# A change to a kernel

A Trainium2 kernel in raw Bass. Each change is traced through the code before it is run; then its result is given, and at the end why.

## The inputs

From the reference program:

~~~python
kernel_name = 'mk_hybrid_d2_jaxref_r8_94bdb5'
~~~

The reference program's inputs, by name, type and shape:

~~~text
L0_attn_a_x: float32 [16, 512, 128]
L0_attn_a_WQ: float32 [128, 128]
L0_attn_a_bQ: float32 [128]
L0_attn_a_WK: float32 [128, 128]
L0_attn_a_bK: float32 [128]
L0_attn_a_WV: float32 [128, 128]
L0_attn_a_bV: float32 [128]
L0_attn_a_WO: float32 [128, 128]
L0_attn_a_bO: float32 [128]
L0_attn_a_rel_pos_table: float32 [511, 16]
L0_attn_b_in_proj_w: float32 [512, 128]
L0_attn_b_conv_w: float32 [256, 4]
L0_attn_b_conv_b: float32 [256]
L0_attn_b_x_proj_w: float32 [40, 256]
L0_attn_b_dt_proj_w: float32 [256, 8]
L0_attn_b_dt_proj_b: float32 [256]
L0_attn_b_A_log: float32 [256, 16]
L0_attn_b_Dp: float32 [256]
L0_attn_b_out_proj_w: float32 [128, 256]
L0_ffn_wf: float32 [128, 128]
L0_ffn_uf: float32 [128, 128]
L0_ffn_bf: float32 [128]
L0_ffn_wi: float32 [128, 128]
L0_ffn_ui: float32 [128, 128]
L0_ffn_bi: float32 [128]
L0_ffn_wc: float32 [128, 128]
L0_ffn_uc: float32 [128, 128]
L0_ffn_bc: float32 [128]
L0_ffn_wo: float32 [128, 128]
L0_ffn_uo: float32 [128, 128]
L0_ffn_bo: float32 [128]
L0_ffn_in_c: float32 [128]
L1_attn_a_Wq: float32 [128, 128]
L1_attn_a_bq: float32 [128]
L1_attn_a_Wl: float32 [128, 32]
L1_attn_a_bl: float32 [32]
L1_attn_a_Wk: float32 [32, 128]
L1_attn_a_bk: float32 [128]
L1_attn_a_Wv: float32 [32, 128]
L1_attn_a_bv: float32 [128]
L1_attn_a_Wo: float32 [128, 128]
L1_attn_a_bo: float32 [128]
L1_attn_b_Wq: float32 [128, 128]
L1_attn_b_Wk: float32 [128, 128]
L1_attn_b_Wv: float32 [128, 128]
L1_attn_b_Wo: float32 [128, 128]
L1_ffn_router_w: float32 [8, 128]
L1_ffn_expert_w1: float32 [8, 512, 128]
L1_ffn_expert_w2: float32 [8, 128, 512]
~~~

## The kernel

This version passes the check below. Parts that the changes do not touch are left out, as marked.

~~~python
import itertools
from contextlib import ExitStack
import concourse.bass as bass
from concourse import mybir
F32 = mybir.dt.float32
BF16 = mybir.dt.bfloat16
I32 = mybir.dt.int32
ds = bass.ds
ALU = mybir.AluOpType
ACT = mybir.ActivationFunctionType
X = mybir.AxisListType.X
P = 128
NB = 16
T = 512
NTOK = NB * T
HEADS, DK = 16, 8
# ... lines 17 to 38 left out
    def sem(self, name):
        self.sems.append(self.nc.alloc_semaphore(self.prefix + name))
        return self.sems[-1]
# ... lines 42 to 204 left out
def layer_norm(core, x, xn, w):
    AHEAD = 2
# ... lines 207 to 229 left out
def recurrent_ffn(core, x, xn, w, bias):
    H = T // 2
    G = 3
    with core.phase() as ph:
# ... lines 234 to 291 left out
        def _(dve):
# ... lines 293 to 298 left out
            with dve.Fori(0, NB) as t:
                for h in range(2):
# ... lines 301 to 303 left out
                    dve.tensor_tensor(kept[:, h], gate[:, h * G], ch, ALU.mult).then_inc(partial, 1)
# ... lines 305 to 308 left out
                    dve.tensor_tensor(ch, kept[:, h], added[:, h], ALU.add).then_inc(c_ready, 1)
# ... lines 310 to 312 left out
            with dve.Fori(0, NB // 2) as i:
                for u in range(2):
                    dve.wait_ge(wo_ready, 2 * i + u + 1)
                    dve.wait_ge(h_ready, 2 * i + u + 1)
                    dve.tensor_tensor(pre[:, u], from_c[:, :], out_ps[:, u], ALU.add).then_inc(pre_ready, 1)
# ... lines 318 to 343 left out
class Routing:
# ... lines 345 to 355 left out
        self.rows = ph.sb("rows", [P, RING_ROWS, TOPK, QT, ROW])
# ... lines 357 to 365 left out
        self.best, self.slot = ph.sb("best", [P, TOPK, QT]), ph.sb("slot", [P, TOPK, QT])
# ... lines 367 to 423 left out
        both = [P, TOPK, QT, E]
# ... lines 425 to 434 left out
    def scale_logits(self, eng, m):
        eng.wait_ge(self.rstd_ready, m + 1)
        eng.tensor_tensor(self.logits[:, :, :], self.raw[:, :, P:WIDE],
                          self.rstd[:, :].unsqueeze(2).to_broadcast([P, QT, E]), ALU.mult).then_inc(self.logits_ready, 1)
    def scale_rows(self, eng, m):
# ... lines 440 to 443 left out
        for r in range(TOPK):
            eng.tensor_tensor(self.rows[:, u, r, :, 0:P], self.raw[:, :, 0:P], by, ALU.mult).then_inc(self.raw_read, 1)
        eng.tensor_copy(self.rows[:, u, :, :, P + 1].bitcast(I32), self.tables["home"][:, :, QT * m:QT * m + QT]
                        ).then_inc(self.rows_ready, 1)
    def parts(self, eng, m):
# ... lines 449 to 451 left out
        eng.tensor_scalar(self.part_log[:, 0], self.norm_log[:, :], -1.0, None, ALU.mult).then_inc(self.parts_ready, 1)
    def locate(self, eng, then, m):
# ... lines 454 to 460 left out
        both = [P, TOPK, QT, E]
# ... lines 462 to 464 left out
        eng.tensor_copy(self.index[:, u], self.slot[:, :, :]).then_inc(self.located, 1)
        eng.wait_ge(self.part_ready, m + 1)
        eng.wait_ge(self.rows_ready, m + 1)
        eng.tensor_copy(self.rows[:, u, :, :, P], self.part[:, :, :]).then_inc(self.marked, 1)
    def scatter(self, pool, m, at, to):
# ... lines 470 to 474 left out
        for k in range(at, to):
            r, t = k // QT, k % QT
            pool.indirect_dma_start(self.rows_dram, bass.IndirectOffsetOnAxis(self.index[:, u, r, t:t + 1], 0),
                                    self.rows[:, u, r, t, :], None).then_inc(self.sent[u], 16)
# ... lines 479 to 510 left out
        then(dve.tensor_tensor_scan(out=upto[:, :], data0=self.tables["ones"][:, 0:E], data1=number[:, :], initial=0.0,
                                    op0=ALU.mult, op1=ALU.add))
# ... lines 513 to 530 left out
def run_tiles(core, rows_dram, back_dram, w_dram, ident, plan):
    RAW, WB, YB = 8, 4, 3
    with core.phase() as ph:
# ... lines 534 to 616 left out
        def _(act):
# ... lines 618 to 622 left out
            def bend(j):
                for k in range(BANKS):
                    act.wait_ge(hid_mm, BANKS * j + k + 1)
                    if k == 0 and j >= 2:
                        act.wait_ge(out_mm, j - 1)
                    act.activation(hidden[:, j % 2, k * HB:(k + 1) * HB].rearrange("p f r -> p (f r)"),
                                   hid_ps[:, j % HB, k], ACT.Gelu).then_inc(gelu, 1)
# ... lines 630 to 638 left out
        def _(dve):
            def weigh(j):
# ... lines 641 to 643 left out
                dve.tensor_tensor(y[:, j % YB], out_ps[:, j % 2, 0:R].rearrange("p (c d) -> p c d", c=C),
                                  raw[:, j % RAW, :, P:P + 1].to_broadcast([P, C, P]), ALU.mult).then_inc(weighed, 1)
# ... lines 646 to 659 left out
    S = 2
    with core.phase() as ph:
        back = ph.sb("back", [P, D, 4, TOPK, P])
        pair = ph.sb("pair", [P, S, 4, P])
# ... lines 664 to 705 left out
PLACES = len(Q_PARTS)
ROWS = PLACES * DK
SHIFT_ROWS = 2
MASKED = -1e30
LOWEST = -3e38
def project(core, x, stacks, v_dram, w, first_loads=None):
    latent, rotary = "wl" in w, "cos" in w
    C = 32 if latent else P
    PB, XB = 3, 4
    SIDES = 2 if rotary else 1
    VB = 1 if rotary else 2
    with core.phase() as ph:
        xn = ph.sb("xn", [P, XB, T])
# ... lines 719 to 743 left out
        def _(pe):
            def sides(n):
                pe.wait_ge(norm.normed, n + 1)
                if latent:
                    if n >= 1:
                        pe.wait_ge(lat_read, n)
                    pe.matmul(lat_ps[0:C, :], w["wl"], xn[:, n % XB], start=True, stop=True).then_inc(lat_mm, 1)
# ... lines 751 to 823 left out
        def _(dve):
            def rotated(n, s):
# ... lines 826 to 828 left out
                dve.tensor_tensor(by_cos[:, s], w["cos"], side_ps[:, s, 0], ALU.mult).then_inc(side_read, 1)
                dve.tensor_tensor(by_sin[:, s], w["sin"], side_ps[:, s, 1], ALU.mult).then_inc(side_read, 1)
# ... lines 831 to 836 left out
            def v_of(n):
                buffer_stored(dve, n)
                dve.wait_ge(v_mm, n + 1)
                dve.tensor_tensor(v_sb[:, n % PB].rearrange("p c d -> p (c d)"), w["bv"], v_ps[:, n % VB], ALU.add
# ... lines 841 to 863 left out
        def _(pool):
            def whole_of(n):
                for s in range(2):
# ... lines 867 to 869 left out
                    pool.tensor_tensor(whole[:, s, n % 2], by_cos[:, s], by_sin[:, s], ALU.add
# ... lines 871 to 882 left out
        def _(sp):
            def store(n, u):
                for first, count in STEPS:
                    for s in range(2):
                        dst = stacks[s][n, :, first:first + count]
# ... lines 888 to 890 left out
                sp.dma_start(v_dram[n].rearrange("p c g d -> p (c g d)"), v_sb[:, u].rearrange("p c d -> p (c d)")
# ... lines 892 to 901 left out
def attend(core, x, stacks, v_dram, shift_dram, w, scale, causal, bias=None, routed=None):
    AHEAD = 2
    if causal:
# ... lines 905 to 909 left out
        misc_at = dict(MT=1, OT=3, WO=5, BT=5, RA=5, RB=5)
    else:
# ... lines 912 to 914 left out
        misc_at = dict(MT=1, OT=3, WO=6, BT=7, RA=6, RB=6)
    NTILE = len(tiles)
    tile_width = [sum(width for _, width, _, _ in tile) for tile in tiles]
    tile_at = [sum(tile_width[:i]) for i in range(NTILE)]
    place = {c: tile_at[i] + at for i, tile in enumerate(tiles) for at, _, c, _ in tile}
    RING = 3
    USES_OF_GROUP = 4 * NTILE
    UNROLL = 1 if USES_OF_GROUP % RING == 0 else RING
    FROM, TO = (3 if routed else UNROLL), NB - 1
    GROUPS = 4 * NB
    HALF = P // 2
    BY_DVE, BY_POOL, LATE = set(), set(), None
    EXP_ORDER = list(itertools.product(range(2), range(NTILE)))
# ... lines 928 to 933 stand in the diff
    def dve_no(group, pair, i, r):
        return 2 * len(BY_DVE) * group + 2 * sorted(BY_DVE).index((pair, i)) + r + 1
    def pool_no(group, pair, i, r):
        return 2 * len(BY_POOL) * group + 2 * sorted(BY_POOL).index((pair, i)) + r + 1
    TURNS = [(0, 1)] if causal else [(0,), (1,)]
    def bank(v, g, pair, i, r):
        return (USES_OF_GROUP * (4 * v + g) + 2 * NTILE * pair + 2 * i + r) % RING
    with core.phase() as ph:
        s_q, s_k = ph.sb("s_q", [P, 2, 2, T], BF16), ph.sb("s_k", [P, 2, 2, T], BF16)
        t_q, t_k = ph.sb("t_q", [P, 2, 2, T], BF16), ph.sb("t_k", [P, 2, 2, T], BF16)
        v_raw, v_st = ph.sb("v_raw", [P, 2, 4, 4, DK]), ph.sb("v_st", [P, 2, 4, 4, 32])
        probs = ph.sb("probs", [P, 2, 4, sum(tile_width)])
        row_max = ph.sb("row_max", [P, 2, 2, 2, 4])
        shift = ph.sb("shift", [16, 2, SHIFT_ROWS, P], BF16)
        o_sb = ph.sb("o_sb", [P, T])
        inv = ph.sb("inv", [P, 4, 2 * 4])
        o_n = ph.sb("o_n", [P, 4, HEADS, DK])
# ... lines 951 to 956 stand in the diff
        s_loaded = [ph.sem(f"s_loaded{u}") for u in range(2)]
        t_loaded = [ph.sem(f"t_loaded{u}") for u in range(2)]
        v_loaded = [ph.sem(f"v_loaded{u}") for u in range(2)]
        m_stored = [ph.sem(f"m_stored{u}") for u in range(2)]
        s_mm = ph.sem("s_mm")
        s_read = ph.sem("s_read")
# ... lines 963 to 995 left out
        def exists(b, k):
            return not isinstance(b, int) or 4 * b + k < GROUPS
# ... lines 998 to 1000 left out
        def _(sp):
            def heads_of(src, bb, g, r):
                return src[ds(bb, 1), 4 * DK * g:4 * DK * (g + 1)
                           ].rearrange("a (q r d) i t -> r (a d i) q t", q=2, r=2)[r]
            def load_s(b, k):
                bb, g = spread(b, k)
                for dst, src in ((s_q, stacks[0]), (s_k, stacks[1])):
                    for r in range(2):
                        sp.dma_start(dst[HALF * r:HALF * r + ROWS, g % 2], heads_of(src, bb, g, r)
                                     ).then_inc(s_loaded[g % 2], 16)
            def load_t(no, b, k):
                bb, g = spread(b, k)
                for dst, src in ((t_q, stacks[0]), (t_k, stacks[1])):
                    for r in range(2):
                        sp.dma_start(dst[HALF * r:HALF * r + ROWS, g % 2], heads_of(src, bb, g, r)
                                     ).then_inc(t_loaded[g % 2], 16)
                store_m(no, b, k)
                sp.wait_ge(m_stored[g % 2], 16 * (2 * bb + g // 2) + 16)
                for r in range(2):
                    at = HALF * r + ROWS
                    sp.dma_start(t_q[at:at + SHIFT_ROWS, g % 2].rearrange("r q (c t) -> r (q c) t", c=4),
                                 shift_dram[ds(bb, 1), 4 * g + 2 * r:4 * g + 2 * r + 2
                                            ].rearrange("a q c r t -> (a r) (q c) t")).then_inc(t_loaded[g % 2], 16)
                if not (isinstance(bb, int) and 4 * bb + g < 2):
                    sp.wait_ge(v_ready, 4 * bb + g + 1)
                sp.dma_start(v_raw[:, g % 2].rearrange("p c j d -> p c (j d)"),
                             v_dram[ds(bb, 1), :, :, g].rearrange("a p c d -> (a p) c d")
                             ).then_inc(v_loaded[g % 2], 16)
            def store_m(no, b, k):
                bb, g = spread(b, k)
# ... lines 1031 to 1036 stand in the diff
            load_s(0, 2)
            sp.wait_ge(zeroed, 3)
            load_t(PREPARED, 0, 0)
            def step(b, g):
                n = 4 * b + g
                if exists(b, g + 3):
                    sp.wait_ge(s_mm, USES_OF_GROUP * (n + 1) + USES_OF_GROUP)
                    load_s(b, g + 3)
                if exists(b, g + 1):
                    if not (isinstance(b, int) and n == 0):
                        sp.wait_ge(t_mm, USES_OF_GROUP * n)
# ... lines 1048 to 1060 left out
            if rt:
                rt.fill_tails(sp)
            for u in range(2):
                sp.wait_ge(s_loaded[u], 64 * (GROUPS // 2))
                sp.wait_ge(t_loaded[u], 96 * (GROUPS // 2))
                sp.wait_ge(v_loaded[u], 16 * (GROUPS // 2))
# ... lines 1067 to 1072 stand in the diff
            for two in range(2):
                at = 2 * DK * two + DK
                pool.memset(v_st[:, two, :, :, at:at + 1], 1.0).then_inc(zeroed, 1)
            pool.wait_ge(zeroed, 4)
            pool.sem_inc(v_ready, 2)
            def values(b, g):
                n = 4 * b + g
                pool.wait_ge(v_loaded[g % 2], 16 * (2 * b + g // 2) + 16)
# ... lines 1081 to 1086 stand in the diff
                    j = 2 * pair + r
                    pool.wait_ge(t_copied, pool_no(4 * b + g, pair, i, r))
                    tile = probs[:, g % 2, j, tile_at[i]:tile_at[i] + width]
                    pool.tensor_tensor(tile, tile, bias["t_whole"][:, 4 * g + j, first - c * P:first - c * P + width],
                                       ALU.add).then_inc(t_biased, 1)
            if not rt:
# ... lines 1093 to 1099 left out
            def then(ins):
                no[0] += 1
                ins.then_inc(rt.pool_step, 1)
                pool.wait_ge(rt.pool_step, no[0])
            def stage_x(m, added, read):
                pool.wait_ge(misc_read, added + 1)
# ... lines 1106 to 1127 stand in the diff
                    rt.parts(pool, b - 2)
            rt.locate(pool, then, NB - 3)
            rt.scatter(pool, NB - 3, 0, 8)
            rt.scatter(pool, NB - 2, 0, 8)
            rt.scatter(pool, NB - 1, 0, 8)
            for u in range(RING_ROWS):
                pool.wait_ge(rt.sent[u], 16 * TOPK * QT * (NB // RING_ROWS))
        @block.tensor
        def _(pe):
            pe.sem_inc(pv_mm, 2)
            pe.wait_ge(zeroed, 4)
            def scores_s(b, v, k, pair, i, r):
                bb, g = spread(b, k)
                if pair == 0 and i == 0 and r == 0:
                    pe.wait_ge(s_loaded[g % 2], 64 * (2 * bb + g // 2) + 64)
# ... lines 1143 to 1148 stand in the diff
                mm.then_inc(s_mm, 1)
            def t_bank_free(b, g, pair, i, r):
                back = 2 * NTILE * pair + 2 * i + r - RING
                group = 4 * b + g
                if back < 0:
                    if isinstance(group, int) and group == 0:
                        return
                    back, group = back + USES_OF_GROUP, group - 1
                pair_was, i_was, r_was = back // (2 * NTILE), back % (2 * NTILE) // 2, back % 2
                if (pair_was, i_was) in BY_DVE:
                    pe.wait_ge(biased, dve_no(group, pair_was, i_was, r_was))
                elif (pair_was, i_was) in BY_POOL:
                    pe.wait_ge(t_copied, pool_no(group, pair_was, i_was, r_was))
                else:
                    pe.wait_ge(expd, exp_no(group, pair_was, i_was, r_was))
            def scores_t(b, v, g, pair, i, heads):
                if pair == 0 and i == 0 and 0 in heads:
                    pe.wait_ge(t_loaded[g % 2], 96 * (2 * b + g // 2) + 96)
                banks = [bank(v, g, pair, i, r) for r in range(2)]
                for r in heads:
                    t_bank_free(b, g, pair, i, r)
                for piece, (at, width, c, first) in enumerate(tiles[i]):
                    last = piece == len(tiles[i]) - 1
                    masked = causal and bias is None and first == c * P
                    parts = 3 if bias is not None and (pair, i) not in BY_DVE | BY_POOL else 0
                    out = [t_ps[:, banks[r], at:at + width] for r in range(2)]
                    for r in heads:
                        rows = slice(HALF * r, HALF * r + ROWS + SHIFT_ROWS)
                        mm = pe.matmul(out[r], t_k[rows, g % 2, pair, c * P:(c + 1) * P],
                                       t_q[rows, g % 2, pair, first:first + width],
# ... lines 1179 to 1181 left out
                    for q in range(parts):
                        for k in range(2):
                            for r in heads:
                                rows = slice(HALF * r, HALF * r + HALF)
                                done = q == 2 and k == 1
                                mm = pe.matmul(out[r], bias["flip"][rows, k],
                                               bias["t"][q][rows, k, 2 * g + pair, first - c * P:first - c * P + width],
# ... lines 1189 to 1191 left out
                    for k in range(2 if masked else 0):
                        for r in heads:
                            rows = slice(HALF * r, HALF * r + HALF)
                            mm = pe.matmul(out[r][:, 0:P], w["ident16"][rows, k], w["mask_t"][rows, k],
# ... lines 1196 to 1198 left out
            def pv(b, k, c, at, to):
                n, g = 4 * b + k, k % 4
                if bias is None and causal and c < 3:
                    pe.wait_ge(expd, exp_no(n, 1, c, 1))
                if not causal and c == 0:
                    pe.wait_ge(expd, USES_OF_GROUP * (n + 1))
                if bias is not None and c < 2:
                    pe.wait_ge(expd, min(max(exp_no(n, pair, c, 1) for pair in range(2)), USES_OF_GROUP * GROUPS + 2))
# ... lines 1207 to 1212 left out
                first = c * P if causal else 0
# ... lines 1214 to 1222 left out
            def mt(no, b, k):
                bb, g = spread(b, k)
                if not (isinstance(no, int) and no == 0):
                    use(no)
                pe.wait_ge(s_read, RING + USES_OF_GROUP * (4 * bb + g) + USES_OF_GROUP)
# ... lines 1228 to 1240 left out
            def wo(no):
                use(no)
                pe.matmul(misc[:, :], w["wo"], o_cat[:, :], start=True, stop=True).then_inc(misc_mm, 1)
# ... lines 1244 to 1256 left out
            def step(b, v, g):
                started = 4 * b + g if isinstance(b, int) else 99
                for pair, i in itertools.product(range(2), range(NTILE)):
# ... lines 1260 to 1267 left out
                    if at == misc_at["MT"] and exists(b, g + 1):
# ... lines 1269 to 1271 left out
                    if at == misc_at["WO"] and g == 2 and started >= 4:
                        wo(use_no(b, g, "WO"))
# ... lines 1274 to 1296 left out
            if rt:
                pe.wait_ge(s_read, RING + USES_OF_GROUP * GROUPS)
                rt.count(pe, s_ps[:, 0], NB - 2).then_inc(late_mm, 1)
            ot(end_use("OT3"), NB - 1, 3)
            bt(end_use("BT"))
            wo(end_use("WO"))
# ... lines 1303 to 1308 left out
        def _(act):
# ... lines 1310 to 1327 left out
            def take_late_counts(m):
                act.wait_ge(late_mm, 1)
                act.wait_ge(rt.located, m)
                act.activation(rt.counts[:, :, :, :].rearrange("p k t e -> p (k t e)"),
                               s_ps[:, 0, COUNTS_AT:COUNTS_AT + 2 * QT * E], ACT.Copy).then_inc(rt.counted, 1)
# ... lines 1333 to 1358 left out
                act.wait_ge(misc_mm, 1)
                act.activation(rt.turn_w[:, P:WIDE], misc[:, 0:E], ACT.Copy).then_inc(misc_read, 1)
            def evacuate(b, k, before):
                act.wait_ge(pv_mm, 2 + 4 * b + k + 1)
                if before is not None:
                    act.wait_ge(misc_mm, before + 1)
# ... lines 1365 to 1370 stand in the diff
                        act.wait_ge(t_biased, pool_no(group, pair, i, r))
                    else:
                        act.wait_ge(biased, dve_no(group, pair, i, r))
                    exps = probs[:, group % 2, 2 * pair + r, tile_at[i]:tile_at[i] + tile_width[i]]
                    act.activation(exps, exps, ACT.Exp, scale=scale).then_inc(expd, 1)
# ... lines 1376 to 1381 left out
            def step(b, v, g):
                started = 4 * b + g if isinstance(b, int) else 99
                for pair, i, r in itertools.product(range(2), range(NTILE), range(2)):
                    first = pair == 0 and i == 0 and r == 0
                    if first and causal:
                        evacuate_due(b, g, started)
                    if not (BY_POOL and (pair, i) in BY_DVE):
                        act.wait_ge(t_mm, USES_OF_GROUP * (4 * b + g) + 2 * NTILE * pair + 2 * i + r + 1)
                    if first:
                        act.wait_ge(pv_mm, 4 * b + g + 1)
                    exps = probs[:, g % 2, 2 * pair + r, tile_at[i]:tile_at[i] + tile_width[i]]
                    tile = t_ps[:, bank(v, g, pair, i, r), 0:tile_width[i]]
                    if (pair, i) in BY_POOL:
# ... lines 1395 to 1400 stand in the diff
                        if (pair, i) == (0, 2):
                            exp_added(4 * b + g, 0, 0)
                        if (pair, i) == (1, 1):
                            exp_added(4 * b + g, 0, 1)
                            exp_added(4 * b + g, 1, 0)
                    if first and not causal:
                        evacuate_due(b, g, started)
                    at = NTILE * pair + i
# ... lines 1409 to 1438 left out
            if BY_POOL:
                exp_added(GROUPS - 1, 1, 1)
# ... lines 1441 to 1468 left out
        def _(dve):
            dve.sem_inc(s_read, RING)
            def maxima(b, v, k, pair, i):
                bb, g = spread(b, k)
                for r in range(2):
                    dve.wait_ge(s_mm, USES_OF_GROUP * (4 * bb + g) + 2 * NTILE * pair + 2 * i + r + 1)
                    if causal:
                        dve.sem_inc(s_seen, 1)
                    for at, width, c in s_tiles[i]:
# ... lines 1478 to 1484 stand in the diff
                                                            ALU.add, ALU.max, found)
                        else:
                            read = dve.tensor_reduce(found, scores, X, ALU.max)
                    read.then_inc(s_read, 1)
            def add_bias(b, v, g, pair, i):
                (_, width, c, first), = tiles[i]
                for r in range(2):
                    j = 2 * pair + r
                    dve.wait_ge(t_mm, USES_OF_GROUP * (4 * b + g) + 2 * NTILE * pair + 2 * i + r + 1)
                    if (pair, i) == min(BY_DVE) and r == 0:
                        dve.wait_ge(pv_mm, 4 * b + g + 1)
                    dve.tensor_tensor(probs[:, g % 2, j, tile_at[i]:tile_at[i] + width],
                                      t_ps[:, bank(v, g, pair, i, r), 0:width],
                                      bias["t_whole"][:, 4 * g + j, first - c * P:first - c * P + width], ALU.add
                                      ).then_inc(biased, 1)
            def shift_high(no, b, k):
                bb, g = spread(b, k)
                n = 4 * bb + g
                dve.wait_ge(misc_mm, no + 1)
                if not (isinstance(n, int) and n < 2):
                    dve.wait_ge(m_stored[g % 2], 16 * (2 * bb + g // 2))
                dve.tensor_scalar(shift[:, g % 2, 0], misc[0:16, 0:P], -1.0, None, ALU.mult).then_inc(shift_ready, 1)
            def shift_low(b, k):
                bb, g = spread(b, k)
                dve.wait_ge(shift_ready, 4 * bb + g + 1)
                dve.scalar_tensor_tensor(shift[:, g % 2, 1], misc[0:16, 0:P], -1.0, shift[:, g % 2, 0],
                                         ALU.mult, ALU.subtract).then_inc(misc_read, 1)
# ... lines 1512 to 1514 left out
            def divide(b, k):
                half = k // 2
                dve.wait_ge(inverted, 2 * b + half + 1)
                dve.tensor_tensor(o_n[:, :, 8 * half:8 * half + 8, :], by_head(misc)[:, :, :, 0:DK],
                                  inv[:, :, :].unsqueeze(3).to_broadcast([P, 4, 8, DK]), ALU.mult
                                  ).then_inc(misc_read, 1)
            def by_head(bank):
                return bank[:, :].rearrange("p (c m d) -> p c m d", c=4, m=8)
# ... lines 1523 to 1525 left out
            def add(no, b):
                dve.wait_ge(misc_mm, no + 1)
                dve.scalar_tensor_tensor(tok(x, b), misc[:, :], w["bo"], tok(x, b), ALU.add, ALU.add
                                         ).then_inc(misc_read, 1)
            for k in range(2):
                for pair, i in itertools.product(range(2), range(NTILE)):
# ... lines 1532 to 1535 left out
            def step(b, v, g):
                started = 4 * b + g if isinstance(b, int) else 99
                for pair, i in itertools.product(range(2), range(NTILE)):
                    at = NTILE * pair + i
                    if (pair, i) in BY_DVE:
                        add_bias(b, v, g, pair, i)
                    if exists(b, g + AHEAD):
                        maxima(b, v, g + AHEAD, pair, i)
                    if at == misc_at["MT"] and exists(b, g + 1):
                        shift_high(use_no(b, g, "MT"), b, g + 1)
                    if at == misc_at["MT"] + 1 and exists(b, g + 1):
# ... lines 1547 to 1551 left out
                    if at == misc_at["WO"] and g == 2 and started >= 4:
                        add(use_no(b, g, "WO"), b - 1)
# ... lines 1554 to 1581 left out
            add(end_use("WO"), NB - 1)
# ... lines 1583 to 1590 left out
STATE, RANK, TAPS = 16, 8, 4
# ... lines 1592 to 1602 left out
def relative_bias(core, whole_dram, t_whole, s_bias, flip16, windows, s_windows):
    with core.phase() as ph:
# ... lines 1605 to 1609 left out
        s_mm, s_copied = ph.sem("s_mm"), ph.sem("s_copied")
# ... lines 1611 to 1621 left out
        def _(pe):
            def s_turn(head):
                if head >= 4:
                    pe.wait_ge(s_copied, head - 3)
                pe.matmul(s_turned[:, head % 4], flip16, s_bias[:, head], start=True, stop=True).then_inc(s_mm, 1)
# ... lines 1627 to 1646 left out
        def _(dve):
            dve.tensor_copy(flip[:, :], flip16).then_inc(flip_ready, 1)
            for head in range(HEADS):
                dve.wait_ge(s_mm, head + 1)
                dve.tensor_copy(s_bias[:, head], s_turned[:, head % 4]).then_inc(s_copied, 1)
def mamba_in(core, xn, mamba_dram, c_dram, rows_dram, w):
    OB = 3
    with core.phase() as ph:
# ... lines 1655 to 1676 left out
        def _(pe):
            def x_in(n):
                if n >= 1:
                    pe.wait_ge(x_taken, 4 * n)
                for h in range(2):
                    pe.matmul(x_ps[:, h], w["in_w"][:, h], tok(xn, n), start=True, stop=True).then_inc(x_mm, 1)
            def z_in(n):
                if n >= 1:
                    pe.wait_ge(z_taken, 2 * n)
                for h in range(2):
                    pe.matmul(z_ps[:, h], w["in_w"][:, 2 + h], tok(xn, n), start=True, stop=True).then_inc(z_mm, 1)
# ... lines 1688 to 1754 left out
        def _(dve):
            dve.memset(late[:, :, 0:TAPS - 1], 0.0).then_inc(padded, 1)
            def taps(n, h):
                dve.wait_ge(x_taken, 4 * n + 2 * h + 2)
                for k in range(TAPS - 1):
                    if k:
                        dve.wait_ge(tapped, 6 * n + 3 * h + k)
                    dve.scalar_tensor_tensor(conv[:, h, (k + 1) % 2], late[:, h, k:k + T],
                                             w["conv_w"][:, h, k:k + 1], conv[:, h, k % 2],
                                             ALU.mult, ALU.add).then_inc(tapped, 1)
# ... lines 1765 to 1808 left out
def mamba_scan(core, x, mamba_dram, c_dram, rows_dram, w):
# ... lines 1810 to 1824 left out
    with core.phase() as ph:
# ... lines 1826 to 1828 left out
        small = ph.sb("small", [P, 2, T])
        log1 = ph.sb("log1", [P, 2, T])
        lost = ph.sb("lost", [P, 2, T])
        above = ph.sb("above", [P, 2, T])
        dt, dtx = ph.sb("dt", [P, 2, 2, T]), ph.sb("dtx", [P, 2, 2, T])
        b_sb = ph.sb("b_sb", [P, RB, T])
        room = w["room"].rearrange("p (n t) -> p n t", t=T)
# ... lines 1836 to 2013 left out
        def _(act):
# ... lines 2015 to 2017 left out
            def magnitude(b, u, h):
                act.wait_ge(step_loaded[u], 16 * (b // 2) + 16 if isinstance(b, int) else 8 * (b - u) + 16)
                act.activation(small[:, h], inp[:, u, 4 + h], ACT.Abs).then_inc(soft, 1)
            def decayed(b, h):
                act.wait_ge(soft, 1 + 6 * b + 3 * h + 1)
                act.activation(small[:, h], small[:, h], ACT.Exp, scale=-1.0).then_inc(soft, 1)
            def rounded(b, h):
                act.wait_ge(soft, 1 + 6 * b + 3 * h + 2)
                act.activation(lost[:, h], small[:, h], ACT.Identity, bias=w["one"]).then_inc(back, 1)
# ... lines 2027 to 2030 left out
            def positive(b, u, h):
                act.activation(above[:, h], inp[:, u, 4 + h], ACT.Relu).then_inc(above_ready, 1)
            def logarithm(b, h):
                act.wait_ge(soft, 1 + 6 * b + 3 * h + 2)
                act.activation(log1[:, h], small[:, h], ACT.Ln, bias=w["one"]).then_inc(soft, 1)
# ... lines 2036 to 2093 left out
        def _(pool):
            def scale_input(b, u, h):
# ... lines 2096 to 2098 left out
                pool.tensor_tensor(dtx[:, u, h], dt[:, u, h], inp[:, u, h], ALU.mult).then_inc(dtx_ready, 1)
# ... lines 2100 to 2135 left out
        def _(dve):
# ... lines 2137 to 2140 left out
            dve.tensor_scalar(rate[:, :, :], rate[:, :, :], -1.0, None, ALU.mult).then_inc(rate_ready, 1)
            dve.memset(da[:, :, T:T + 1], 0.0).then_inc(rate_ready, 1)
            for h in range(2):
                dve.tensor_scalar(skip_w[:, h], w["ident"], w["d"][:, h:h + 1], None, ALU.mult).then_inc(skip_ready, 1)
# ... lines 2145 to 2152 left out
            def scan(b, n, first):
# ... lines 2154 to 2157 left out
                dve.tensor_tensor_scan(out=state[:, n % RS], data0=da[:, n % RA], data1=dbx[:, n % R], initial=0.0,
                                       op0=ALU.mult, op1=ALU.add).then_inc(scanned, 1)
            def times_c(b, u, n):
# ... lines 2161 to 2164 left out
                dve.tensor_tensor(by_half(prod[:, prod_slot(u, n)]), by_half(state[:, n % RS]),
                                  c_ps[:, :].unsqueeze(1).to_broadcast([P, 2, T]), ALU.mult).then_inc(prod_ready, 1)
            def gate(b, u):
                for h in range(2):
                    dve.wait_ge(acc_mm, 2 * RP + 2 * D * b + 2 * D - 1 + h)
                    dve.wait_ge(out_mm, b + 1)
                    dve.tensor_tensor(gated[:, h], y_ps[:, h], inp[:, u, 2 + h], ALU.mult).then_inc(gated_ready, 1)
# ... lines 2172 to 2191 left out
SMALL = ("centre", "mean_mat", "eps", "ffn_w", "ffn_bias", "router", "l0_w", "l0_b", "mla_w", "mla_b", "rot_w",
         "latent_w", "latent_b", "latent_kv", "in_w", "conv_w", "conv_b", "x_w", "dt_w", "dt_b", "a_log", "d", "out_w", "one", "mask_row") + SMALL16
def program(nc, a, out, phases=PHASES):
    with ExitStack() as ctx:
        core = Core(nc, ctx)
        def sb(name, shape, dt=F32):
            return ctx.enter_context(nc.sbuf_tensor(name, shape, dt))
        x, xn = sb("x", [P, NTOK]), sb("xn", [P, NTOK])
        small = {}
        loads = []
        for name in SMALL:
            small[name] = sb("c_" + name, list(a[name].shape), BF16 if name in SMALL16 else F32)
            loads.append((small[name].ap(), a[name]))
# ... lines 2205 to 2208 left out
        stacks = [nc.dram_tensor(f"stack_{s}", [NB, P, PLACES, T], BF16).ap() for s in "qk"]
        shift_dram = nc.dram_tensor("shifts", [NB, HEADS, 4, SHIFT_ROWS, P], BF16).ap()
        v_dram = nc.dram_tensor("values", [NB, P, 4, 4, 32], F32).ap()
        masks = {name: small[name][:, :, :] for name in ("ident16", "mask_t")}
        masks["mask_row"] = small["mask_row"][:, :]
        masks["one"] = small["one"][:, 0:1]
# ... lines 2215 to 2217 left out
        masks["ident"] = ident[:, :]
        norm_w = dict(centre=small["centre"][:, :], mean_mat=small["mean_mat"][:, :], eps=small["eps"][:, 0:1])
        rows_dram = nc.dram_tensor("routed_rows", [EMPTY + SPARE * R, ROW], F32).ap()
        back_dram = nc.dram_tensor("weighed_rows", [TOPK * NTOK + FILLS * R, P], F32).ap()
        plan = xn[:, NTOK // 2:NTOK // 2 + 2 * TILES].bitcast(I32).rearrange("p (k j) -> p k j", k=2)
        def routing(empty_now):
            return small["router"][:, :], a, norm_w, rows_dram, plan, xn, empty_now
        for name in phases:
            if name == "norm":
                layer_norm(core, x, xn, norm_w)
            elif name == "ffn0":
                recurrent_ffn(core, x, xn, small["ffn_w"], small["ffn_bias"])
            elif name == "ffn1":
                run_tiles(core, rows_dram, back_dram, a["w12"], ident, plan)
                add_back(core, x, back_dram, ident)
            elif name == "mamba":
                mw = {k: small[k] for k in ("in_w", "conv_w", "conv_b", "x_w", "dt_w", "dt_b", "out_w", "d")}
                mamba_in(core, xn, mamba_dram, c_dram, bc_rows_dram, mw)
                mw.update(a_log=small["a_log"][:, :, :], ident=ident[:, :], one=small["one"][:, 0:1])
                select = xn[0:3 * STATE, :].bitcast(BF16)[:, 0:STATE * P].rearrange("p (s c) -> p s c", c=P)
                mw.update(select=select, select_dram=a["select"], room=xn[:, STATE * P // 2:])
                mamba_scan(core, x, mamba_dram, c_dram, bc_rows_dram, mw)
            elif name == "attn_a0":
                lb = small["l0_b"]
                with core.phase() as ph:
# ... lines 2243 to 2245 left out
                    t_whole = xn[:, :].rearrange("p (h t) -> p h t", h=HEADS)
                    t_bias = [parts[:, j] for j in range(3)]
                    with core.phase() as inner:
                        bv = inner.sb("bv", [P, 4 * P])
                        load_once(core, [(bv[:, :], a["l0_bv"])])
                        lw = small["l0_w"]
                        project(core, x, stacks, v_dram,
                                dict(norm_w, wq=lw[:, 0], wk=lw[:, 1], wv=lw[:, 2], bq=lb[:, 0:1], bk=lb[:, 1:2], bv=bv[:, :]),
                                lambda sp: load_windows(sp, rel_dram, t_bias, s_bias, windows, s_windows))
                    relative_bias(core, whole_dram, t_whole, s_bias, small["flip"][:, :], windows, s_windows)
                    attend(core, x, stacks, v_dram, shift_dram, dict(masks, wo=small["l0_w"][:, 3], bo=lb[:, 2:3]),
                           DK ** -0.5, causal=True,
                           bias=dict(flip=small["flip16"][:, :, :], t=t_bias, t_whole=t_whole, s=s_bias))
            elif name == "attn_a1":
                lw, mb = small["latent_w"], small["mla_b"]
                with core.phase() as ph:
                    bv = ph.sb("bv", [P, 4 * P])
                    load_once(core, [(bv[:, :], a["mla_bv"])])
                    project(core, x, stacks, v_dram, dict(
# ... lines 2265 to 2271 stand in the diff
                    bv, cos, sin = ph.sb("bv", [P, 4 * P]), ph.sb("cos", [P, T]), ph.sb("sin", [P, T])
                    turned = ph.sb("turned", [P, 2, P])
                    load_once(core, [(cos[:, :], a["cos"]), (sin[:, :], a["sin"])], zero=bv, turn=(turned, small["rot_w"]))
                    project(core, x, stacks, v_dram, dict(
                        norm_w, wq=small["rot_w"][:, 0], wk=small["rot_w"][:, 1], wv=small["rot_w"][:, 2],
                        wq_turned=turned[:, 0], wk_turned=turned[:, 1], cos=cos[:, :], sin=sin[:, :], bv=bv[:, :]))
                attend(core, x, stacks, v_dram, shift_dram, dict(masks, wo=small["rot_w"][:, 3], bo=0.0),
                       DK ** -0.5, causal=True, routed=routing(False))
        store_x(core, out, x, ident)
def load_once(core, loads, zero=None, turn=None):
    with core.phase() as ph:
# ... lines 2283 to 2290 left out
        def _(dve):
            if zero is not None:
                dve.memset(zero[:, :], 0.0).then_inc(made, 1)
            if turn is not None:
# ... lines 2295 to 2297 left out
                dve.tensor_scalar(d[:, :, :, 0], s[:, :, :, 1], -1.0, None, ALU.mult).then_inc(made, 1)
                dve.tensor_copy(d[:, :, :, 1], s[:, :, :, 0]).then_inc(made, 1)
def lay_out(inputs):
# ... lines 2301 to 2308 left out
    o["ffn_w"] = c(np.stack([f["L0_ffn_" + n].T for n in ("wf", "uf", "wi", "ui", "wc", "uc", "wo", "uo")], 1))
    o["ffn_bias"] = c(np.stack([f["L0_ffn_" + n] for n in ("bf", "bi", "bc", "bo", "in_c")], 1))
# ... lines 2311 to 2321 left out
    o["nowhere"] = c(TOPK * NTOK + R * np.arange(FILLS)[None, :, None] + C * q[:, None, None] + np.arange(C)[None, None, :]
# ... lines 2323 to 2329 left out
    o["mla_w"] = c(np.stack([f["L1_attn_a_Wq"], f["L1_attn_a_Wo"][lies]], 1))
    o["mla_b"] = c(np.stack([f["L1_attn_a_" + n] for n in ("bq", "bk", "bo")], 1))
# ... lines 2332 to 2340 left out
    above = np.where(i[None, :] > i[:, None], np.float32(MASKED), np.float32(0))
    o["mask_t"] = halves(c(above.T))
    o["mask_row"] = c(np.concatenate([np.zeros((P, T - P), np.float32), above], 1))
# ... lines 2344 to 2367 left out
    rows = np.arange(3 * STATE) % STATE
# ... lines 2369 to 2384 left out
~~~

## The check

Each version is built for the chip and then run in the instruction-level simulator with its race detector on. The run must end, and the outputs must be finite and agree with the reference within bounds. A version can fail by a data race, a semaphore race, a deadlock, NaN or inf, wrong values, a read of memory that it has not written, or a refusal by the build. The simulator fills memory that was never written with NaN and refuses most reads of bytes that still belong to an earlier tile.

## Change 1, to the kernel above

~~~diff
--- before.py
+++ after.py
@@ -928,6 +928,10 @@
     if bias is not None:
         BY_DVE, BY_POOL, LATE = {(1, 0)}, {(0, 0), (0, 1), (1, 1)}, (1, 1)
         EXP_ORDER = [(1, 1), (0, 2), (0, 0), (0, 1), (1, 0), (1, 2)]
+    FOLDED = None if causal else (0, 1)
+    HALF_T = T // 2
+    def s_no(group, pair, i, r):
+        return USES_OF_GROUP * group + 2 * NTILE * pair + 2 * i + r + 1
     def exp_no(group, pair, i, r):
         later = 1 if (pair, i) == LATE else 0
         return USES_OF_GROUP * (group + later) + 2 * EXP_ORDER.index((pair, i)) + r + 1
@@ -951,6 +955,10 @@
         o_cat = ph.sb("o_cat", [P, T])
         tried = ph.sb("tried", [P, RING, T], BF16)
         s_seen = ph.sem("s_seen")
+        k_emptied, k_turned, bent = ph.sem("k_emptied"), ph.sem("k_turned"), ph.sem("bent")
+        if FOLDED:
+            k_less = w["room"][:, 0:HALF_T].bitcast(BF16).rearrange("p (u t) -> p u t", u=2)
+            above = w["room"][:, HALF_T:HALF_T + T].rearrange("p (r t) -> p r t", r=2)
         t_ps, s_ps = ph.ps("t_ps", [P, RING, T]), ph.ps("s_ps", [P, RING, T])
         o_ps, misc = ph.ps("o_ps", [P, T]), ph.ps("misc", [P, T])
         zeroed = ph.sem("zeroed")
@@ -1031,6 +1039,8 @@
                 sp.wait_ge(misc_read, no + 1)
                 sp.dma_start(shift_dram[ds(bb, 1), 4 * g:4 * g + 4].rearrange("a h c r t -> (a h c) r t"),
                              shift[:, g % 2]).then_inc(m_stored[g % 2], 16)
+            if FOLDED:
+                sp.wait_ge(k_emptied, 1)
             load_s(0, 0)
             load_s(0, 1)
             sp.wait_ge(s_mm, USES_OF_GROUP)
@@ -1067,6 +1077,8 @@
                 sp.wait_ge(m_stored[u], 16 * (GROUPS // 2))
         @block.gpsimd
         def _(pool):
+            if FOLDED:
+                pool.memset(s_k[:, :, FOLDED[0], HALF_T:T], 0.0).then_inc(k_emptied, 1)
             pool.memset(t_k[:, :, :, :], 1.0).then_inc(zeroed, 1)
             pool.memset(v_st[:, :, :, :, :], 0.0).then_inc(zeroed, 1)
             pool.wait_ge(zeroed, 2)
@@ -1081,6 +1093,14 @@
                 pool.wait_ge(pv_mm, n + 1)
                 at = 2 * DK * (g % 2)
                 pool.tensor_copy(v_st[:, g % 2, :, :, at:at + DK], v_raw[:, g % 2]).then_inc(v_ready, 1)
+            def turn_k(n):
+                if not FOLDED or n >= GROUPS:
+                    return
+                pool.wait_ge(s_loaded[n % 2], 64 * (n // 2) + 64)
+                if n >= 2:
+                    pool.wait_ge(s_mm, USES_OF_GROUP * (n - 1))
+                pool.tensor_scalar(k_less[:, n % 2], s_k[:, n % 2, FOLDED[0], HALF_T:T], -1.0, None, ALU.mult
+                                   ).then_inc(k_turned, 1)
             def add_bias(b, g, pair, i):
                 (_, width, c, first), = tiles[i]
                 for r in range(2):
@@ -1106,22 +1126,28 @@
                 if read is not None:
                     pool.wait_ge(misc_mm, read + 1)
                 pool.tensor_copy(rt.staged_x[:, :], x[:, T * m:T * m + T]).then_inc(rt.x_staged, 1)
+            for n in range(AHEAD + 1):
+                turn_k(n)
             rt.empty_rows(pool)
             for b in range(NB):
                 values(b, 0)
+                turn_k(4 * b + AHEAD + 1)
                 if b >= 3:
                     rt.locate(pool, then, b - 3)
                     rt.scatter(pool, b - 3, 0, 4)
                 values(b, 1)
+                turn_k(4 * b + 1 + AHEAD + 1)
                 if b >= 3:
                     rt.scatter(pool, b - 3, 4, 8)
                 if b >= 2:
                     rt.scale_logits(pool, b - 2)
                     rt.scale_rows(pool, b - 2)
                 values(b, 2)
+                turn_k(4 * b + 2 + AHEAD + 1)
                 if b >= 2:
                     rt.choose(pool, then, b - 2)
                 values(b, 3)
+                turn_k(4 * b + 3 + AHEAD + 1)
                 if b >= 1:
                     stage_x(b - 1, use_no(b, 2, "WO"), use_no(b, 0, "RB") if b >= 2 else None)
                 if b >= 2:
@@ -1143,6 +1169,15 @@
                 pe.wait_ge(s_read, USES_OF_GROUP * (4 * bb + g) + 2 * NTILE * pair + 2 * i + r + 1)
                 slot = bank(v + k // 4, g, pair, i, r)
                 rows = slice(HALF * r, HALF * r + ROWS)
+                if (pair, i) == FOLDED:
+                    pe.wait_ge(k_turned, 4 * bb + g + 1)
+                    q_of = s_q[rows, g % 2, pair, i * P:(i + 1) * P]
+                    k_of = s_k[rows, g % 2, pair]
+                    pe.matmul(s_ps[:, slot, 0:HALF_T], q_of, k_of[:, HALF_T:T], start=True, stop=True)
+                    pe.matmul(s_ps[:, slot, HALF_T:T], q_of, k_of[:, 0:HALF_T], start=True, stop=False)
+                    pe.matmul(s_ps[:, slot, HALF_T:T], q_of, k_less[rows, g % 2], start=False, stop=True
+                              ).then_inc(s_mm, 1)
+                    return
                 for at, width, c in s_tiles[i]:
                     mm = pe.matmul(s_ps[:, slot, at:at + width], s_q[rows, g % 2, pair, c * P:(c + 1) * P],
                                    s_k[rows, g % 2, pair, 0:width], start=True, stop=True)
@@ -1365,6 +1400,14 @@
                 act.activation(o_sb[:, :], o_ps[:, :], ACT.Copy).then_inc(evacuated, 1)
             if BY_POOL:
                 act.sem_inc(expd, 2)
+            def bend(group, v, r):
+                act.wait_ge(s_mm, s_no(group, *FOLDED, r))
+                if group:
+                    act.wait_ge(s_read, RING + s_no(group - 1, *FOLDED, r))
+                act.activation(above[:, r], s_ps[:, bank(v, group % 4, *FOLDED, r), HALF_T:T], ACT.Relu).then_inc(bent, 1)
+            for group in range(AHEAD if FOLDED else 0):
+                for r in range(2):
+                    bend(group, 0, r)
             def exp_added(group, pair, i):
                 for r in range(2):
                     if (pair, i) in BY_POOL:
@@ -1395,6 +1438,8 @@
                         act.activation(exps, tile, ACT.Copy).then_inc(t_copied, 1)
                     elif (pair, i) not in BY_DVE:
                         act.activation(exps, tile, ACT.Exp, scale=scale).then_inc(expd, 1)
+                    if (pair, i) == FOLDED and exists(b, g + AHEAD):
+                        bend(4 * b + g + AHEAD, v + (g + AHEAD) // 4, r)
                     if BY_POOL and r == 1:
                         if (pair, i) == (0, 1) and started >= 1:
                             exp_added(4 * b + g - 1, 1, 1)
@@ -1478,7 +1523,11 @@
                         slot = bank(v + k // 4, g, pair, i, r)
                         scores = s_ps[:, slot, at:at + width]
                         found = row_max[:, g % 2, r, pair, c:c + 1]
-                        if causal:
+                        if (pair, i) == FOLDED:
+                            dve.wait_ge(bent, 2 * (4 * bb + g) + r + 1)
+                            read = dve.tensor_tensor_reduce(tried[:, slot, 0:HALF_T], s_ps[:, slot, 0:HALF_T], above[:, r],
+                                                            1.0, LOWEST, ALU.add, ALU.max, found)
+                        elif causal:
                             over = (w["mask_row"][:, T - width:T] if bias is None
                                     else bias["s"][:, 4 * g + 2 * pair + r, T - width:T])
                             read = dve.tensor_tensor_reduce(tried[:, slot, at:at + width], scores, over, 1.0, LOWEST,
@@ -2265,7 +2314,8 @@
                         norm_w, wq=small["mla_w"][:, 0], wl=lw[:, :], bl=small["latent_b"][0:32, 0:1],
                         wk=small["latent_kv"][:, 0], wv=small["latent_kv"][:, 1],
                         bq=mb[:, 0:1], bk=mb[:, 1:2], bv=bv[:, :]))
-                attend(core, x, stacks, v_dram, shift_dram, dict(masks, wo=small["mla_w"][:, 1], bo=mb[:, 2:3]),
+                attend(core, x, stacks, v_dram, shift_dram, dict(masks, wo=small["mla_w"][:, 1], bo=mb[:, 2:3],
+                                                                      room=xn[:, NTOK // 2 + T:NTOK // 2 + 3 * T]),
                        DK ** -0.5, causal=False, routed=routing(True))
             elif name == "attn_b1":
                 with core.phase() as ph:
~~~

### Trace

1. The hunks in order.
   - Constants: `FOLDED = None if causal else (0, 1)`, `HALF_T` = 256, and `s_no`, which numbers a use of the `s_ps` ring counting from 1.
   - Phase: semaphores `k_emptied`, `k_turned`, `bent`; views `k_less` and `above` in `w["room"]`.
   - SP waits for `k_emptied` before `load_s(0, 0)`.
   - Pool: a memset of half of pair 0 of `s_k`, then `turn_k(n)`, called for n = 0, 1, 2 and after each `values`.
   - PE: three matmuls for use (0, 1) instead of the plain one.
   - ACT: `bend`, twice two times up front, then one per r in each step.
   - DVE: a fused add and max for use (0, 1).
   - Call: `room=xn[:, NTOK // 2 + T:NTOK // 2 + 3 * T]`, for the non-causal call only.

2. Causal calls. There `FOLDED` is None, so `(pair, i) == FOLDED` is false, `turn_k` returns at once, `range(AHEAD if FOLDED else 0)` is empty and `w["room"]` is not touched. The old `if causal` branch becomes `elif` unchanged. Only three idle semaphores are added.

3. Arithmetic. Let a = q·k for keys 0..255 and c = q·k for keys 256..511. Columns 0:256 of the bank receive c. Columns 256:512 receive a, then a + q·(−k_hi) = a − c. `above` = relu(a − c), and c + relu(a − c) = max(a, c). The maximum over 256 columns is the row maximum over 512 keys. Negating bf16 is exact. The values match up to fp32 rounding.

4. PSUM bits. The second matmul has `start=True` in the bank the first has just written. The Trainium skill's PSUM page says such a matmul clears the bits of the whole bank but not the data, so c survives; nothing adds to columns 0:256 later. The third has `start=False` over columns whose bits the second set, so it adds. The three share one row tile and run in program order. For r = 1 the bank differs, since the use index is one higher modulo 3.

5. Shapes. `misc_at` ends at 7 for this call, so eight steps give NTILE = 4 and `USES_OF_GROUP` = 16. Use (0, 1) is index 2 + r. A 512-wide score tile fills a bank, so `s_tiles[1]` has one piece. Its definition is left out; `q_of` takes block `i`, which agrees with c = 1 in the natural layout.

6. Unwritten rows. `load_s` fills rows `HALF*r : HALF*r+ROWS` only, while `turn_k` reads all 128 partitions of `s_k[:, n % 2, 0, 256:512]`. Does it read NaN? The memset covers `[:, :, FOLDED[0], HALF_T:T]` for both buffers, and SP's `wait_ge(k_emptied, 1)` places it before every load. Padding rows are zero.

7. `turn_k` and its buffers. n = 0 waits for `s_loaded[0]` ≥ 64, n = 1 for `s_loaded[1]` ≥ 64, n = 2 for `s_loaded[0]` ≥ 128 and `s_mm` ≥ 16. Four DMAs of 16 per group give 64. For general n, `s_mm` ≥ 16(n−1) means group n−2 has finished, the previous reader of `k_less[n % 2]`. Last: n = 63 waits for 64·32 = 2048; n = 64 and above return.
   - Can `s_k` be overwritten under Pool's read? The load of group n+3 waits for `s_mm` ≥ 16(n+2), so group n+1 is complete, and its folded matmuls waited for `k_turned` ≥ n+2. The read is before the reload, and `s_loaded` cannot run past the waited value.

8. `above` and the banks. `bend(group, v, r)` waits for `s_mm` ≥ 16·group + 3 + r, then `s_read` ≥ 3 + 16(group−1) + 3 + r. `s_read` starts at RING = 3, so this is exactly DVE's read of the same `above[:, r]` one group before. DVE waits for `bent` ≥ 2·group + r + 1 before reading that bank, so ACT and DVE do not touch it together. PE reuses the bank after the `s_read` increment, which follows ACT's read through DVE.

9. Start-up order. Pool reaches `turn_k(0)` after the zeroing, so PE's `zeroed` ≥ 4 is met. `turn_k(2)` needs group 0's scores, which need `k_turned` ≥ 1, ACT's `bend(0)` and DVE's maxima. ACT's `bend(1)` needs `s_mm` ≥ 19 and 20, from groups 0 and 1 scored up front. No printed line makes that score work wait for a later ACT instruction. The PE prologue is left out.

10. Steady state, step n. PE's folded use of group n+2 needs `turn_k(n+2)`, placed after `values` of group n−1. That `values` waits for `pv_mm` ≥ n, meaning two seeds plus n−2 finished groups, up to n−3. `turn_k(n+2)` needs the load SP issues in step n−1 and scores of group n, done in step n−2. So Pool's deadline for it is step n, the same step in which the product of group n−1 needs `values`. `choose`, `scale_logits` and `stage_x` already had to finish by such a deadline.

11. ACT inside a step. `bend` follows the exp of use (0, 1, r). Score use 5 of group n+2 is the first needing a read behind `bent`; the t bank needing exp index 3 is use 6. Could PE be stuck before issuing score uses 2 and 3? They need reads of the previous group's last use and of use 0, neither behind this `bend`. No cycle appears.

12. Slot in `bend`. It uses `bank(v + (g+AHEAD)//4, group % 4, ...)`; `maxima` uses the same v and `g`. For n = 2, group = 4: v+1, 0 on both. If b is a loop value, `group % 4` and `if group:` act on an expression. `exp_added` indexes by `group % 2` of the same kind of value, yet whether b is ever symbolic there is not printed. How such an expression behaves under `if` is the main open point; the value itself would be right.

13. Room. 1024 fp32 columns: `k_less` takes 256 of them (512 bf16 as 2 × 256), `above` takes 512 more. `plan` begins at `NTOK // 2` and must stay below 512 columns, as `2 * TILES`. `Routing` also receives `xn`; its use of it is left out, so overlap cannot be tested.

14. Legality. Pool reads and writes SBUF only. DVE has one PSUM tensor and one SBUF tensor. Both matmul operands are bf16 on the same partitions. Relu lies in every activation set by the skill's ScalarE page, so no extra table load follows. `tried` slots are rewritten only after `s_read`, PE and `s_mm` have gone round.

15. Weighing. No printed line gives a fault. The riskiest new access is the rewriting of `above`, closed by `act.wait_ge(s_read, RING + s_no(group - 1, *FOLDED, r))`; next is `k_less`, closed by `pool.wait_ge(s_mm, USES_OF_GROUP * (n - 1))`. The remaining doubt is the unseen use of `xn` and the symbolic group. The forecast is a pass.

Verdict before the run: it passes the check (chance of passing: 76 in 100).

### Result

The version passed the check.

## Why change 1 passed

A near version failed with a data race:

~~~text
RaceCondition: Serialization hazard (Pool instruction with Q7 core 0 reading SBUF partitions 64-79 then Pool instruction with Q7 core 4 reading SBUF partitions 64-79): the earlier instruction is Pool instruction #1191 and engine Pool is only synchronized with Pool instructions through #1189 when the current instruction issues; two Q7 cores both reading, or both writing, the same 16 SBUF partitions at the same time can corrupt data and hang the Pool engine (seen on trn2 hardware). Make the Pool engine wait for the earlier instruction's completion before it issues the current one.
Earlier instruction:
[cut]
~~~

From that version to this one:

~~~diff
--- before.py
+++ after.py
@@ -956,5 +956,5 @@
         tried = ph.sb("tried", [P, RING, T], BF16)
         s_seen = ph.sem("s_seen")
-        k_turned, bent = ph.sem("k_turned"), ph.sem("bent")
+        k_emptied, k_turned, bent = ph.sem("k_emptied"), ph.sem("k_turned"), ph.sem("bent")
         if FOLDED:
             k_less = w["room"][:, 0:HALF_T].bitcast(BF16).rearrange("p (u t) -> p u t", u=2)
@@ -1040,4 +1040,6 @@
                 sp.dma_start(shift_dram[ds(bb, 1), 4 * g:4 * g + 4].rearrange("a h c r t -> (a h c) r t"),
                              shift[:, g % 2]).then_inc(m_stored[g % 2], 16)
+            if FOLDED:
+                sp.wait_ge(k_emptied, 1)
             load_s(0, 0)
             load_s(0, 1)
@@ -1076,4 +1078,6 @@
         @block.gpsimd
         def _(pool):
+            if FOLDED:
+                pool.memset(s_k[:, :, FOLDED[0], HALF_T:T], 0.0).then_inc(k_emptied, 1)
             pool.memset(t_k[:, :, :, :], 1.0).then_inc(zeroed, 1)
             pool.memset(v_st[:, :, :, :, :], 0.0).then_inc(zeroed, 1)
@@ -1096,8 +1100,6 @@
                 if n >= 2:
                     pool.wait_ge(s_mm, USES_OF_GROUP * (n - 1))
-                for r in range(2):
-                    rows = slice(HALF * r, HALF * r + ROWS)
-                    pool.tensor_scalar(k_less[rows, n % 2], s_k[rows, n % 2, FOLDED[0], HALF_T:T], -1.0, None, ALU.mult
-                                       ).then_inc(k_turned, 1)
+                pool.tensor_scalar(k_less[:, n % 2], s_k[:, n % 2, FOLDED[0], HALF_T:T], -1.0, None, ALU.mult
+                                   ).then_inc(k_turned, 1)
             def add_bias(b, g, pair, i):
                 (_, width, c, first), = tiles[i]
@@ -1169,5 +1171,5 @@
                 rows = slice(HALF * r, HALF * r + ROWS)
                 if (pair, i) == FOLDED:
-                    pe.wait_ge(k_turned, 2 * (4 * bb + g) + r + 1)
+                    pe.wait_ge(k_turned, 4 * bb + g + 1)
                     q_of = s_q[rows, g % 2, pair, i * P:(i + 1) * P]
                     k_of = s_k[rows, g % 2, pair]
~~~

The easiest place to break is `turn_k` on Pool. A key half sits at partition 0 for r = 0 and at `HALF` = 64 for r = 1, so one instruction per half looks natural, and the near version wrote that with `rows`. Its message has core 0 of #1191 reading partitions 64-79: that operand starts at 64, likely the r = 1 turn. The later instruction reads 64-79 with core 4, so it starts at 0, likely one of the full-width Pool instructions; the message names no line. Pool was synchronized only through #1189, and program order does not hold the cores apart.

The rule comes from the message: two Q7 cores may not read the same 16 partitions at once. The Trainium skill's GPSIMD page adds that consecutive Pool instructions are not a barrier between the Q7 cores.

Here `pool.tensor_scalar(k_less[:, n % 2], s_k[:, n % 2, ...` starts at 0, so each core keeps its own 16 partitions, as in the neighbouring printed copies over all partitions. Full width also reads rows the loads never fill. `pool.memset(s_k[:, :, FOLDED[0], HALF_T:T], 0.0)` writes them, and `sp.wait_ge(k_emptied, 1)` keeps it ahead of the loads. One increment per group matches PE's `4 * bb + g + 1`.

The trace in hindsight. The forecast was right. Steps 6, 7 and 8 carried it: the memset and `k_emptied`, the `k_less` reuse, and `s_read` ≥ 3 + 16(group−1) + 3 + r, which recounts correctly.

The real risk was missed. Step 14 closed Pool with "Pool reads and writes SBUF only" and never compared start partitions with neighbouring Pool instructions; step 6 saw the full-width read only as a NaN question.

Step 5 inferred `s_tiles`, and step 10 leaned on PE order that is left out. The pass settles step 12's doubt about a symbolic group and, in the simulator, step 13's about `xn` overlap. Nothing was run on a chip.

To carry over. When an added Pool instruction works on a slice that does not start at partition 0, compare its start with the neighbouring Pool instructions: without a completion wait between them, differing starts can put two Q7 cores on the same 16 partitions. When widening such a slice to start 0, check who writes the extra rows.
